# A change to a kernel

A Trainium2 kernel in raw Bass. Each change is traced through the code before it is run; then its result is given, and at the end why.

## The inputs

From the reference program:

~~~python
kernel_name = 'mk_adaln_d1_jaxref_r8_563a82'
_drawn_inputs = setup_inputs
def setup_inputs(seed: int=0):
    np.random.seed(seed)
    _w = jnp.asarray
    def _L0_attn_setup():
        import jax, jax.numpy as jnp
        import numpy as np
        D_HEAD = 64
        MASK_FILL = -1000000.0
        key = jax.random.key(seed)
        ks = jax.random.split(key, 5)
        batch, seq, d_model, n_heads, d_head = (4, 256, 128, 16, D_HEAD)
        bound_qkv = float(np.sqrt(6.0 / (d_model + n_heads * d_head)))
        bound_out = float(np.sqrt(6.0 / (d_head + n_heads * d_model)))
        return {'resid': jax.random.normal(ks[0], (batch, seq, d_model), dtype=jnp.float32), 'W_Q': jax.random.uniform(ks[1], (d_model, n_heads, d_head), jnp.float32, -bound_qkv, bound_qkv), 'W_K': jax.random.uniform(ks[2], (d_model, n_heads, d_head), jnp.float32, -bound_qkv, bound_qkv), 'W_V': jax.random.uniform(ks[3], (d_model, n_heads, d_head), jnp.float32, -bound_qkv, bound_qkv), 'W_out': jax.random.uniform(ks[4], (d_head, n_heads, d_model), jnp.float32, -bound_out, bound_out), 'b_out': jnp.zeros((d_model,), dtype=jnp.float32)}
    _L0_attn_in = _L0_attn_setup()
    def _L0_ffn_setup():
        import jax, jax.numpy as jnp
        import numpy as np
        from jax import lax
        D = 128
        H = 512
        E = 8
        TOPK = 2
        key = jax.random.key(seed)
        ks = jax.random.split(key, 7)
        s = 0.02
        return {'x': jax.random.normal(ks[0], (2, 256, D), dtype=jnp.float32), 'W1': jax.random.normal(ks[1], (E, D, H), dtype=jnp.float32) * s, 'b1': jnp.zeros((E, H), dtype=jnp.float32), 'W2': jax.random.normal(ks[2], (E, H, D), dtype=jnp.float32) * s, 'b2': jnp.zeros((E, D), dtype=jnp.float32), 'Wr': jax.random.normal(ks[3], (D, E), dtype=jnp.float32) * s, 'br': jnp.zeros((E,), dtype=jnp.float32)}
    _L0_ffn_in = _L0_ffn_setup()
    _L0_c = _w((lambda *s: np.random.randn(*s).astype(np.float32) * 0.05)(16, 128))
    _L0_wmod = _w((lambda *s: np.random.randn(*s).astype(np.float32) * 0.05)(128, 6 * 128) * 128 ** (-0.5))
    _d = {'L0_attn_resid': _L0_attn_in['resid'], 'L0_attn_W_Q': _L0_attn_in['W_Q'], 'L0_attn_W_K': _L0_attn_in['W_K'], 'L0_attn_W_V': _L0_attn_in['W_V'], 'L0_attn_W_out': _L0_attn_in['W_out'], 'L0_attn_b_out': _L0_attn_in['b_out'], 'L0_ffn_W1': _L0_ffn_in['W1'], 'L0_ffn_b1': _L0_ffn_in['b1'], 'L0_ffn_W2': _L0_ffn_in['W2'], 'L0_ffn_b2': _L0_ffn_in['b2'], 'L0_ffn_Wr': _L0_ffn_in['Wr'], 'L0_ffn_br': _L0_ffn_in['br'], 'L0_c': _L0_c, 'L0_wmod': _L0_wmod}
    _x0 = _d['L0_attn_resid']
    _d['L0_attn_resid'] = jax.random.normal(jax.random.fold_in(jax.random.key(seed), 1), (16, 512, 128), dtype=_x0.dtype)
    del _x0
    return _d
def setup_inputs(seed=0):
    import zlib
    import numpy as np
    out = dict(_drawn_inputs(seed))
    spreads = {'L0_attn_b_out': (0.0, 0.338),
     'L0_ffn_b1': (0.0, 0.8),
     'L0_ffn_b2': (0.0, 0.487),
     'L0_ffn_br': (0.0, 0.46)}
    factors = {'L0_attn_W_Q': 8.0,
     'L0_attn_W_K': 8.0,
     'L0_attn_W_V': 4.134,
     'L0_attn_W_out': 4.081,
     'L0_ffn_W1': 5.97,
     'L0_ffn_W2': 5.39,
     'L0_ffn_Wr': 3.655}
    for name, (base, spread) in spreads.items():
        noise = np.random.default_rng([zlib.crc32(name.encode()), seed]).standard_normal(out[name].shape)
        drawn = base * np.exp(spread * noise) if base else spread * noise
        out[name] = jnp.asarray(drawn.astype(out[name].dtype))
    for name, factor in factors.items():
        out[name] = (out[name] * factor).astype(out[name].dtype)
    return out
~~~

## The kernel

This version passes the check below. Parts that the changes do not touch are left out, as marked.

~~~python
from contextlib import ExitStack
import concourse.bass as bass
from concourse import mybir
F32 = mybir.dt.float32
F32R = mybir.dt.float32r
ALU = mybir.AluOpType
ACT = mybir.ActivationFunctionType
AX = mybir.AxisListType
ds = bass.ds
P = 128
EPS = 1e-5
NEG = -1e30
# ... lines 13 to 16 left out
ROW_AT = {3: 0, 2: 512, 0: 896, 1: 1024}
# ... lines 18 to 27 left out
def adaln_moe_kernel(nc, resid, W_Q, W_K, W_V, W_out, b_out, W1, b1, W2, b2, Wr, br, c_in, wmod, out):
    B, S, D = resid.shape
    NH, DH = W_Q.shape[1], W_Q.shape[2]
    E, _, H = W1.shape
    NT = S // P
    NP = NH // 2
    HC = H // P
    QK = NH * DH
    SCALE = float(DH) ** -0.5
    assert D == P and S == 512 and DH == 64 and NP == 8 and E == 8 and HC == 4 and B >= 3
    with ExitStack() as ctx:
        def sb(name, shape, dt=F32, at=ctx):
            return at.enter_context(nc.sbuf_tensor(name, shape, dt))
        def sem(name):
            return ctx.enter_context(nc.semaphore(name))
        banks = ctx.enter_context(nc.psum_tensor("banks", [P, 8, 512], F32))
        q_bank, k_bank = banks[:, 0, :], banks[:, 1, :]
        s_banks = [banks[:, 2 + i, :] for i in range(4)]
        z_bank, g_bank = banks[:, 6, :], banks[:, 7, :]
        T_BANK = [g_bank, s_banks[0], z_bank, g_bank, s_banks[1]]
        S_BANK = [s_banks[0:2], s_banks[2:4], [z_bank, g_bank]]
        x_all = sb("x_all", [P, B * NT, D])
        ident = sb("ident", [P, P])
        mod_cols = sb("mod_cols", [P, 6, B])
# ... lines 52 to 54 left out
        b1_cols = sb("b1_cols", [P, E * HC])
        b2_cols = sb("b2_cols", [P, E])
        wr_sb = sb("wr_sb", [D, E])
# ... lines 58 to 62 left out
        xn = sb("xn", [P, NT, D])
# ... lines 64 to 83 left out
        with ExitStack() as pa:
            def sa(name, shape, dt=F32):
                return sb(name, shape, dt, pa)
            wq = [sa("wq_hi", [P, QK], F32R), sa("wq_lo", [P, QK], F32R)]
            wk = [sa("wk_hi", [P, QK], F32R), sa("wk_lo", [P, QK], F32R)]
            wv = [sa("wv_hi", [P, QK], F32R), sa("wv_lo", [P, QK], F32R)]
# ... lines 90 to 93 left out
            wo = [sa("wo_hi", [P, NP, D], F32R), sa("wo_lo", [P, NP, D], F32R)]
# ... lines 95 to 97 left out
            mask_w = sa("mask_w", [P, 512])
            z_hi = sa("z_hi", [P, NP, S], F32R)
            z_lo = sa("z_lo", [P, NP, S], F32R)
            v_sb = sa("v_sb", [P, NT, QK])
            probs = sa("probs", [P, 2, 2, HEAD_COLS])
        with ExitStack() as pb:
            def sbb(name, shape, dt=F32):
                return sb(name, shape, dt, pb)
            assert QK == 2 * H and H == S and H == HC * D and 2 * HEAD_COLS == 5 * H
            w1_hi = sbb("w1_hi", [P, E, H], F32R)
            w1_lo = sbb("w1_lo", [P, E, H], F32R)
            w2_hi = sbb("w2_hi", [P, E, HC, D], F32R)
            w2_lo = sbb("w2_lo", [P, E, HC, D], F32R)
            hidden = sbb("hidden", [P, 2, HC, S])
            hid_lo = sbb("hid_lo", [P, 2, HC, S], F32R)
            hid_hi = sbb("hid_hi", [P, 2, HC, S], F32R)
# ... lines 114 to 118 left out
            h_hi = sa("h_hi", [P, S], F32R)
            h_lo = sa("h_lo", [P, S], F32R)
# ... lines 121 to 124 left out
            raw_w = [v_sb[:, i, :] for i in range(3)]
            raw_wo = hidden[:, 1, 2:4, :].rearrange("p c s -> p (c s)")
            zv = probs[:, 1, :, :].rearrange("p b n -> p (b n)")
            wmod_sb = zv[:, 0:6 * D]
            c_rows = zv[0:B, 1024:1024 + D]
            b1_rows = zv[0:E * HC, 1152:1152 + P]
            b2_rows = zv[0:E, 1600:1600 + D]
# ... lines 132 to 135 left out
            silu_c = zv[:, 1408:1408 + B]
            g_sign = [hidden[:, 1, 1, 0:B], hidden[:, 1, 1, 32:32 + B]]
            g_mag = [hidden[:, 1, 1, 64:64 + B], hidden[:, 1, 1, 96:96 + B]]
            flat_w = [tuple(w[:, :] for w in pair_w) for pair_w in (wq, wk, wv)]
# ... lines 140 to 153 left out
            y_result = sa("y_result", [P, NT, D])
# ... lines 155 to 162 left out
                return tuple(w[:, e, :, :].rearrange("p c d -> p (c d)") for w in (w2_hi, w2_lo))
            def raw_of(layer, e):
                return w_raw[:, e, :]
            def expert(b, e):
                return E * b + e
            load_expert = [[sem(f"load_w{layer}_{e}") for e in range(E)] for layer in (1, 2)]
            w_hi_ok, w_split_dve = sem("w_hi_ok"), sem("w_split_dve")
            def wait_split(engine, layer, e):
                engine.wait_ge(w_split_dve, E * (layer - 1) + e + 1)
            def wait_rounded(engine, layer, e):
                engine.wait_ge(w_hi_ok, E * (layer - 1) + e + 1)
            r_stat, r_mv, r_eps, r_rstd, r_xn = (sem(f"r_{n}") for n in ("stat", "mv", "eps", "rstd", "xn"))
            r_T_ps, r_full, r_hi, r_lo = (sem(f"r_{n}") for n in ("T_ps", "full", "hi", "lo"))
            r_logit_ps, r_shift, r_exp, r_w, r_wT_ps, r_wT = (
                sem(f"r_{n}") for n in ("logit_ps", "shift", "exp", "w", "wT_ps", "wT"))
            w_written = sem("w_written")
            w_laid = [sem(f"w_laid_{e}") for e in range(E)]
            r_chain = sem("r_chain")
            hid_ps, hid, hid_hi_act, hid_hi_dve, hid_lo_ok = (
                sem(n) for n in ("hid_ps", "hid", "hid_hi_act", "hid_hi_dve", "hid_lo_ok"))
            y_ps, y_weighted, y_summed, y_gated, out_ps = (
                sem(n) for n in ("y_ps", "y_weighted", "y_summed", "y_gated", "out_ps"))
            y_out, stored = sem("y_out"), sem("stored")
# ... lines 186 to 191 stand in the diff
            pool_zero = sem("pool_zero")
            pool_const = sem("pool_const")
            c_ps, b_ps = sem("c_ps"), sem("b_ps")
            exp_c = sem("exp_c")
            dve_chain = sem("dve_chain")
            c_ok = sem("c_ok")
            silu_ok = sem("silu_ok")
            mod_ok = sem("mod_ok")
            mod_ps = sem("mod_ps")
            gates_ok = sem("gates_ok")
            b_ok = sem("b_ok")
            w_split = sem("w_split")
            first_rounded = sem("first_rounded")
            first_split = sem("first_split")
            qk_ps = sem("qk_ps")
            s_ps = sem("s_ps")
            t_ps = sem("t_ps")
            z_ps = sem("z_ps")
            v_ps = sem("v_ps")
            lnT_ps = sem("lnT_ps")
            o_ps = sem("o_ps")
            oT_ps = sem("oT_ps")
            q_hi = sem("q_hi")
# ... lines 215 to 219 left out
            h_rounded = sem("h_rounded")
# ... lines 221 to 223 left out
            k_lo = sem("k_lo")
            t_dve = sem("t_dve")
            s_masked = sem("s_masked")
            rden = sem("rden")
            z_done = sem("z_done")
            ln_stat = sem("ln_stat")
            ln_mv = sem("ln_mv")
            ln_xn = sem("ln_xn")
            h_rest = sem("h_rest")
            o_gated = sem("o_gated")
            x_mid = sem("x_mid")
            p_norm = sem("p_norm")
            ln_eps = sem("ln_eps")
            ln_rstd = sem("ln_rstd")
            with nc.Block() as block:
                @block.sync
                def _(sp):
                    def body(b, first, last):
                        if not last:
                            sp.wait_ge(x_in, 16 * b + 16)
                            sp.dma_start(x_all[:, ds((b + 1) * NT, NT), :],
                                         resid[ds(b + 1, 1)].rearrange("b (t p) d -> p (b t) d", p=P))\
                                .then_inc(x_in, 16)
# ... lines 247 to 256 stand in the diff
                    def load_second(e):
                        wait_split(sp, 1, e)
                        sp.dma_start(raw_of(2, e).rearrange("p (c d) -> p c d", c=HC),
                                     W2[e].rearrange("(c p) d -> p c d", p=P)).then_inc(load_expert[1][e], 16)
                    def lay_weights(b, first):
                        sp.wait_ge(r_wT, b + 1)
                        sp.dma_start(w_kept[ds(b, 1)].rearrange("b e (t p) -> t e (b p)", p=P), w_T[:, :])\
                            .then_inc(w_written, 16)
                        sp.wait_ge(w_written, 16 * (b + 1))
                        for e in range(E):
                            if not first:
                                sp.wait_ge(y_weighted, expert(b - 1, e) + 1)
                            sp.dma_start(w_rows[:, e, :], w_kept[ds(b, 1), e, :].rearrange("b s -> (b s)").partition_broadcast(P))\
                                .then_inc(w_laid[e], 16)
                    def store(b):
                        sp.wait_ge(y_out, b + 1)
                        sp.dma_start(out[ds(b, 1)].rearrange("b (t p) d -> p (b t) d", p=P), y_result[:, :, :])\
                            .then_inc(stored, 16)
                    load_second(0)
                    load_second(1)
                    lay_weights(0, True)
                    for e in range(2, E):
                        load_second(e)
# ... lines 280 to 284 left out
                    batches(sp, experts)
                    for half in range(2):
                        sp.wait_ge(y_out, B + half)
                        sp.dma_start(out[B - 1, half * 2 * P:(half + 1) * 2 * P].rearrange("(t p) d -> p t d", p=P),
                                     y_result[:, 2 * half:2 * half + 2, :]).then_inc(stored, 16)
                    sp.wait_ge(stored, 16 * (B + 1))
                @block.gpsimd
                def _(pool):
                    def inv_std(b):
                        wait_alone(pool, ln_mv, NT * b + NT)
                        pool.tensor_scalar(var_eps[:, :], meanvar[:, :, 1], EPS, 1.0, ALU.add, ALU.mult)\
# ... lines 296 to 298 left out
                    pool.memset(ident[:, :], 0.0).then_inc(pool_zero, 1)
                    pool.memset(mask_w[:, :], 0.0).then_inc(pool_zero, 1)
                    pool.memset(neg_half[:, :], -0.5).then_inc(pool_const, 1)
                    pool.wait_ge(pool_zero, 2)
                    pool.affine_select(out=ident[:, :], in_=ident[:, :], compare_op=ALU.not_equal, fill=1.0,
                                       base=0, pattern=[[-1, P]], channel_multiplier=1).then_inc(pool_const, 1)
                    pool.affine_select(out=mask_w[:, 384:512], in_=mask_w[:, 384:512], compare_op=ALU.is_ge,
# ... lines 306 to 310 left out
                    for half in range(2):
                        pool.dma_start(raw_wo[half * DH:(half + 1) * DH, :].rearrange("p (n d) -> p n d", n=NP),
                                       wo_v[half]).then_inc(load_w[3], 16)
# ... lines 314 to 317 left out
                    def router_inv_std(b):
                        wait_alone(pool, r_mv, NT * b + NT)
                        pool.tensor_scalar(var_eps[:, :], meanvar[:, :, 1], EPS, 1.0, ALU.add, ALU.mult).then_inc(r_eps, 1)
# ... lines 321 to 324 left out
                    def add_expert(b, e):
# ... lines 326 to 328 left out
                        pool.tensor_tensor(acc[:, :], acc[:, :], y_w[:, :], ALU.add).then_inc(y_summed, 1)
# ... lines 330 to 355 left out
                def _(pe):
# ... lines 357 to 360 left out
                    h_cols = (h_hi[:, :], h_lo[:, :])
                    def project_q(b, p):
                        pe.wait_ge(h_rest, b + 1)
                        if not isinstance(b, int) or b > 0 or p > 0:
                            pe.wait_ge(q_lo, pair(1, b, p))
                        cols = slice(p * P, (p + 1) * P)
                        split_product(q_bank, (wq[0][:, cols], wq[1][:, cols]), h_cols).then_inc(qk_ps, 1)
                    def project_k(b, p):
                        if not isinstance(b, int) or b > 0 or p > 0:
                            pe.wait_ge(k_lo, pair(1, b, p))
                        cols = slice(p * P, (p + 1) * P)
                        split_product(k_bank, (wk[0][:, cols], wk[1][:, cols]), h_cols).then_inc(qk_ps, 1)
                    def h_transposes(b):
                        pe.wait_ge(ln_xn, NT * b + NT)
                        for t in range(NT):
                            mm = pe.transpose(s_banks[3][:, t * P:(t + 1) * P], xn[:, t, :], ident[:, :])
                        mm.then_inc(lnT_ps, 1)
                    def scores(b, p, u, begin, young):
# ... lines 379 to 388 left out
                        for r in UNITS[u]:
# ... lines 390 to 392 left out
                            for q, k, start, stop in ((q_hi2, k_hi2, True, False), (q_lo2, k_hi2, False, False),
                                                      (q_hi2, k_lo2, False, True)):
                                for h in range(2):
                                    own = slice(h * DH, (h + 1) * DH)
                                    mm = pe.matmul(S_BANK[u][h][:, at:at + n], q[own, p % 2, rows],
                                                   k[own, p % 2, 0:n], start=start, stop=stop)
                        mm.then_inc(s_ps, 1)
# ... lines 400 to 404 left out
                    def transposes(b, p, u, begin, step=None):
# ... lines 406 to 415 left out
                        for h, c, r, at in T_UNITS[u]:
                            src = ROW_AT[r] + c * P
                            mm = pe.transpose(T_BANK[u][:, at:at + P], probs[:, p % 2, h, src:src + P], ident[:, :])
                        mm.then_inc(t_ps, 1)
                    def weigh_values(b, p, step=None):
# ... lines 421 to 425 left out
                        for c in range(NT):
                            for h in range(2):
                                n = S - c * P
                                hc = (2 * p + h) * DH
                                mm = pe.matmul(z_bank[h * DH:(h + 1) * DH, c * P:S], v_sb[:, c, hc:hc + DH],
                                               probs_T[:, h, KEY_AT[c]:KEY_AT[c] + n], start=(c == 0), stop=(c == NT - 1))
                        mm.then_inc(z_ps, 1)
                    def values(b, p, n, i):
                        t, half = i % 4, (i // 4) % 2
                        if i == 8:
                            pe.wait_ge(h_rest, b + 2)
                        pe.wait_ge(s_masked, pair(8, b, p) + 8)
                        toks, cols = slice(t * P, (t + 1) * P), slice(half * 512, half * 512 + 512)
                        split_product(s_banks[2 + n], (h_hi[:, toks], h_lo[:, toks]),
                                      (wv[0][:, cols], wv[1][:, cols])).then_inc(v_ps, 1)
                    def project_out(b, half, masked):
                        pe.wait_ge(z_done, pair(1, b, 4 * half + 4))
                        pe.wait_ge(s_masked, masked)
                        for p in range(4 * half, 4 * half + 4):
                            begin, end = p == 4 * half, p == 4 * half + 3
                            pe.matmul(s_banks[3], wo[0][:, p, :], z_hi[:, p, :], start=begin, stop=False)
                            pe.matmul(s_banks[3], wo[1][:, p, :], z_hi[:, p, :], start=False, stop=False)
                            mm = pe.matmul(s_banks[3], wo[0][:, p, :], z_lo[:, p, :], start=False, stop=end)
                        mm.then_inc(o_ps, 1)
                    def attention_T(b, masked):
# ... lines 451 to 453 left out
                        for t in range(NT):
                            mm = pe.transpose(s_banks[3][:, t * P:(t + 1) * P], attn_T[:, t * P:(t + 1) * P], ident[:, :])
                        mm.then_inc(oT_ps, 1)
                    def norm_T(b, bank=hT_bank):
                        pe.wait_ge(r_xn, NT * b + NT)
                        for t in range(NT):
                            mm = pe.transpose(bank[:, t * P:(t + 1) * P], xn[:, t, :], ident[:, :])
                        mm.then_inc(r_T_ps, 1)
                    def router_logits(b, bank=logit_bank):
                        pe.wait_ge(r_full, b + 1)
                        for t in range(NT):
                            mm = pe.matmul(bank[:, t * E:(t + 1) * E], hf[:, t * P:(t + 1) * P],
                                           wr_sb[:, :], start=True, stop=True)
                        mm.then_inc(r_logit_ps, 1)
                    def weights_T(b, bank=wT_bank):
                        pe.wait_ge(r_w, b + 1)
                        pe.transpose(bank[0:NT * E, 0:P], w_now[:, :, :].rearrange("p t e -> p (t e)"), ident[:, :])\
                            .then_inc(r_wT_ps, 1)
                    def first_chunk(b, e, c, begin):
                        if not begin:
                            pe.wait_ge(hid, HC * expert(b, e - 1) + c + 1)
                        cols = slice(c * P, (c + 1) * P)
                        pe.matmul(banks[:, c, :], w1_hi[:, e, cols], h_hi[:, :], start=True, stop=False)
                        pe.matmul(banks[:, c, :], w1_lo[:, e, cols], h_hi[:, :], start=False, stop=False)
                        pe.matmul(banks[:, c, :], w1_hi[:, e, cols], h_lo[:, :], start=False, stop=True)\
                            .then_inc(hid_ps, 1)
                    def first_layer(b, e):
                        if e == 0:
                            pe.wait_ge(r_lo, b + 1)
                        for c in range(HC):
                            first_chunk(b, e, c, False)
                    def second_layer(b, e, young):
# ... lines 486 to 488 left out
                        for c in range(HC):
                            pe.wait_ge(hid_lo_ok, HC * expert(b, e) + c + 1)
# ... lines 491 to 493 left out
                            mm = pe.matmul(y_bank, w2_hi[:, e, c, :], lo, start=False, stop=(c == HC - 1))
                        mm.then_inc(y_ps, 1)
                    def sum_T(b):
                        pe.wait_ge(y_gated, b + 1)
                        for t in range(NT):
                            mm = pe.transpose(out_bank[:, t * P:(t + 1) * P], acc_gated[:, t * P:(t + 1) * P],
                                              ident[:, :])
                        mm.then_inc(out_ps, 1)
                    def body(b, first, last):
                        if not first:
                            values(b - 1, NP - 1, 0, 8)
                        for p in range(NP):
# ... lines 506 to 508 left out
                            if begin:
                                pe.wait_ge(b_ok, 1)
# ... lines 511 to 533 left out
                            if has_next:
                                project_q(*nxt)
                            if begin:
                                pe.wait_ge(w_split, 2)
                            if has_next:
                                project_k(*nxt)
# ... lines 540 to 549 left out
                            if p == 4 and not first:
                                attention_T(b - 1, pair(8, b, p) + 8)
                            if p == 5 and not last:
                                pe.wait_ge(s_masked, pair(8, b, p) + 8)
                                h_transposes(b + 1)
                            if p == 5 and last:
                                pe.wait_ge(s_masked, pair(8, b, p) + 8)
                                norm_T(0, s_banks[3])
                            if p == 7 and last:
                                pe.wait_ge(s_masked, pair(8, b, p) + 8)
                                router_logits(0, s_banks[2])
                            if not begin:
                                transposes(*prev, 2, young, (b, p))
                                transposes(*prev, 3, young, (b, p))
                                transposes(*prev, 4, young, (b, p))
                            if len(now) > 2:
                                pe.wait_ge(v_done, 1)
                                values(b, p, 1, now[2])
                                pe.wait_ge(v_done, 2)
                            if now and p < 7:
                                values(b, p, 0, now[-1])
                            if p == 2 and not first:
                                project_out(b - 1, 1, pair(8, b, p) + 8)
                            if first and p == 6:
# ... lines 574 to 596 stand in the diff
                    transposes(end, NP - 1, 0, False)
                    transposes(end, NP - 1, 1, False)
                    pe.wait_ge(r_lo, 1)
                    wait_split(pe, 1, 0)
                    first_chunk(0, 0, 0, True)
                    first_chunk(0, 0, 1, True)
                    transposes(end, NP - 1, 2, False)
                    transposes(end, NP - 1, 3, False)
                    transposes(end, NP - 1, 4, False)
                    pe.wait_ge(t_act, pair(2, end, NP - 1) + 1)
                    first_chunk(0, 0, 2, True)
                    pe.wait_ge(t_dve, pair(3, end, NP - 1) + 3)
                    first_chunk(0, 0, 3, True)
                    weigh_values(end, NP - 1)
                    weights_T(0, s_banks[2])
                    wait_split(pe, 1, 1)
                    first_chunk(0, 1, 0, False)
                    first_chunk(0, 1, 1, False)
                    project_out(end, 1, pair(8, end, NP))
                    first_chunk(0, 1, 2, False)
                    first_chunk(0, 1, 3, False)
                    attention_T(end, None)
                    def experts(b, first, last):
# ... lines 620 to 648 left out
                    for t in range(NT):
                        if t % 2 == 0:
                            pe.wait_ge(half_gated, t // 2 + 2)
                        mm = pe.transpose(banks[:, 6 + t // 2, t % 2 * P:(t % 2 + 1) * P], acc_gated[:, t * P:(t + 1) * P],
                                          ident[:, :])
                        if t % 2 == 1:
                            mm.then_inc(out_ps, 1)
                @block.scalar
                def _(act):
                    def h_evac(b):
                        act.wait_ge(lnT_ps, b + 1)
                        if not isinstance(b, int) or b > 0:
                            act.wait_ge(h_rest, b)
                        act.activation(hf[:, :], s_banks[3], ACT.Identity, bias=mod_cols[:, 0, ds(b, 1)],
                                       scale=mod_cols[:, 1, ds(b, 1)]).then_inc(h_full, 1)
                    def round_q(b, p, reused):
                        act.wait_ge(qk_ps, pair(2, b, p) + 1)
                        if reused:
                            act.wait_ge(s_ps, pair(3, b, p) - 3)
                        act.activation(q_hi2[:, p % 2, :], q_bank, ACT.Copy).then_inc(q_hi, 1)
                    def round_k(b, p):
                        act.wait_ge(qk_ps, pair(2, b, p) + 2)
                        act.activation(k_hi2[:, p % 2, :], k_bank, ACT.Copy).then_inc(k_hi, 1)
# ... lines 672 to 676 left out
                    def exponentials(b, p, h, u, rows=None):
                        for i, r in enumerate(UNITS[u]):
# ... lines 679 to 684 left out
                                           accum_out=denom[:, p % 2, col:col + 1]).then_inc(p_exp, 1)
                    def round_h(b):
                        act.wait_ge(h_full, b + 1)
                        if not isinstance(b, int) or b > 0:
                            act.wait_ge(qk_ps, pair(2, b, 0))
                        act.activation(h_hi[:, :], hf[:, :], ACT.Copy).then_inc(h_rounded, 1)
                    def round_z(b, p):
                        act.wait_ge(z_ps, pair(1, b, p) + 1)
                        act.activation(z_hi[:, p, :], z_bank, ACT.Copy).then_inc(z_rounded, 1)
                    def half_out(b):
                        act.wait_ge(o_ps, 2 * b + 1)
                        if not isinstance(b, int) or b > 0:
                            act.wait_ge(o_gated, b)
                        act.activation(o_part[:, :], s_banks[3], ACT.Identity, bias=bo_gated[:, ds(b, 1)],
                                       scale=gate_cols[:, 0, ds(b, 1)]).then_inc(o_half, 1)
                    def values_out(b, n, i):
                        cols = slice((i // 4) % 2 * 512, (i // 4) % 2 * 512 + 512)
                        act.wait_ge(v_ps, 8 * b + i + 1)
                        act.activation(v_sb[:, i % 4, cols], s_banks[2 + n], ACT.Copy).then_inc(v_done, 1)
                    def round_weights(i):
                        (hi, lo), raw, load = flat_w[i], (raw_w + [raw_wo])[i], load_w[i]
                        begin = P if i < 2 else 0
                        act.wait_ge(load, 32 if i == 3 else 16)
# ... lines 708 to 726 stand in the diff
                        act.wait_ge(r_T_ps, b + 1)
                        if not isinstance(b, int) or b > 0:
                            act.wait_ge(r_lo, b)
                        else:
                            act.wait_ge(h_rest, B)
                        act.activation(hf[:, :], bank, ACT.Identity, bias=mod_cols[:, 3, ds(b, 1)],
                                       scale=mod_cols[:, 4, ds(b, 1)]).then_inc(r_full, 1)
                    def logit_exp(b):
                        act.wait_ge(r_shift, b + 1)
                        act.activation(expd[:, :, :], shifted[:, :, :], ACT.Exp).then_inc(r_exp, 1)
                    def router_round_h(b):
                        act.wait_ge(r_full, b + 1)
                        if not isinstance(b, int) or b > 0:
                            act.wait_ge(hid_ps, HC * expert(b, 0))
                        else:
                            act.wait_ge(qk_ps, 2 * NP * B)
                        act.activation(h_hi[:, :], hf[:, :], ACT.Copy).then_inc(r_hi, 1)
                    def weights_out(b, bank=wT_bank):
                        act.wait_ge(r_wT_ps, b + 1)
                        if not isinstance(b, int) or b > 0:
                            act.wait_ge(w_written, 16 * b)
                        act.activation(w_T[:, :], bank[0:NT * E, 0:P], ACT.Copy).then_inc(r_wT, 1)
                    def gate_sum(b):
# ... lines 750 to 757 left out
                    def hidden_chunk(b, e, c, young):
                        act.wait_ge(hid_ps, HC * expert(b, e) + c + 1)
                        if not young:
                            act.wait_ge(hid_lo_ok, HC * expert(b, e - 2) + c + 1)
                        act.activation(hidden[:, e % 2, c, :], banks[:, c, :], ACT.Gelu,
                                       bias=b1_cols[:, e * HC + c:e * HC + c + 1]).then_inc(hid, 1)
                    def round_chunk(b, e, c, young):
                        act.wait_ge(hid, HC * expert(b, e) + c + 1)
# ... lines 766 to 768 left out
                    def body(b, first, last):
                        for p in range(NP):
# ... lines 771 to 802 left out
                            if p == 5 and last:
                                router_h_evac(0, s_banks[3])
# ... lines 805 to 825 left out
                    weights_out(0, s_banks[2])
# ... lines 827 to 862 left out
                def _(dve):
# ... lines 864 to 871 left out
                    def ln_apply(b, tiles=range(NT)):
                        dve.wait_ge(ln_rstd, b + 1)
                        if not isinstance(b, int) or b > 0:
                            dve.wait_ge(lnT_ps, b)
                        for t in tiles:
                            dve.tensor_scalar(xn[:, t, :], x_all[:, ds(b * NT + t, 1), :].rearrange("p a d -> p (a d)"),
                                              meanvar[:, t, 0:1], rstd[:, t:t + 1], ALU.subtract, ALU.mult)\
                                .then_inc(ln_xn, 1)
                    def rest_h(b):
                        dve.wait_ge(h_rounded, b + 1)
                        dve.tensor_tensor(h_lo[:, :], hf[:, :], h_hi[:, :].bitcast(F32), ALU.subtract).then_inc(h_rest, 1)
                    def rest_q(b, p):
                        dve.wait_ge(q_hi, pair(1, b, p) + 1)
                        dve.tensor_tensor(q_lo2[:, p % 2, :], q_bank, q_hi2[:, p % 2, :].bitcast(F32),
                                          ALU.subtract).then_inc(q_lo, 1)
                    def rest_k(b, p):
                        dve.wait_ge(k_hi, pair(1, b, p) + 1)
                        dve.tensor_tensor(k_lo2[:, p % 2, :], k_bank, k_hi2[:, p % 2, :].bitcast(F32),
                                          ALU.subtract).then_inc(k_lo, 1)
                    def evac_T(b, p, u, begin):
# ... lines 892 to 894 left out
                        bank = T_BANK[u]
                        if u < 4:
                            dst, src = probs_T[:, u // 2, 0:512], bank
                        else:
                            dst, src = probs_T[:, :, 1024:1280], bank.rearrange("p (h n) -> p h n", h=2)
                        dve.tensor_copy(dst, src).then_inc(t_dve, 1)
                    def mask_and_max(b, p, h, u):
                        wait_alone(dve, s_ps, pair(3, b, p) + (2, 3, 1)[u])
                        for r in UNITS[u]:
                            at, n, col = ROW_AT[r], (r + 1) * P, ROW_IN_BANK[r]
                            dve.tensor_tensor_reduce(out=probs[:, p % 2, h, at:at + n],
                                                     in0=S_BANK[u][h][:, col:col + n],
                                                     in1=mask_w[:, 512 - n:512], scale=-SCALE, scalar=BIG,
                                                     op0=ALU.add, op1=ALU.min,
# ... lines 909 to 913 left out
                    def rest_z(b, p):
                        dve.wait_ge(z_rounded, pair(1, b, p) + 1)
                        dve.tensor_tensor(z_lo[:, p, :], z_bank, z_hi[:, p, :].bitcast(F32), ALU.subtract)\
                            .then_inc(z_done, 1)
                    def gate_attention(b):
# ... lines 919 to 922 left out
                        dve.scalar_tensor_tensor(out=attn_T[:, :], in0=s_banks[3], scalar=gate_cols[:, 0, ds(b, 1)],
                                                 in1=o_part[:, :], op0=ALU.mult, op1=ALU.add).then_inc(o_gated, 1)
                    def add_attention(b):
                        dve.wait_ge(oT_ps, b + 1)
                        xs = x_all[:, ds(b * NT, NT), :]
                        dve.tensor_tensor(xs, s_banks[3].rearrange("p (t d) -> p t d", t=NT), xs, ALU.add)\
                            .then_inc(x_mid, 1)
                    done = [0]
                    def link(ins):
                        done[0] += 1
                        ins.then_inc(dve_chain, 1)
                        dve.wait_ge(dve_chain, done[0])
# ... lines 935 to 938 left out
                    def split_weights(i):
                        (hi, lo), raw = flat_w[i], (raw_w + [raw_wo])[i]
                        begin = P if i < 2 else 0
                        dve.wait_ge(w_rounded, i + 1)
                        dve.tensor_tensor(lo[:, begin:QK], raw[:, begin:QK], hi[:, begin:QK].bitcast(F32), ALU.subtract)\
                            .then_inc(w_split, 1)
                    def split_first(i):
                        (hi, lo), raw = flat_w[i], raw_w[i]
                        dve.wait_ge(first_rounded, i + 1)
                        dve.tensor_tensor(lo[:, 0:P], raw[:, 0:P], hi[:, 0:P].bitcast(F32), ALU.subtract)\
                            .then_inc(first_split, 1)
                    def gate(g):
                        raw, sign, mag = mod_cols[:, (2, 5)[g], :], g_sign[g], g_mag[g]
                        link_alone(dve.tensor_scalar(sign, raw, 0.0, 2.0, ALU.is_ge, ALU.mult))
                        link_alone(dve.tensor_scalar(sign, sign, 1.0, None, ALU.subtract))
                        link_alone(dve.tensor_tensor(mag, raw, sign, ALU.mult))
                        dve.scalar_tensor_tensor(out=gate_cols[:, g, :], in0=mag, scalar=GATE_MIN, in1=sign,
                                                 op0=ALU.max, op1=ALU.mult).then_inc(gates_ok, 1)
                    def gate_bias():
                        dve.wait_ge(gates_ok, 1)
                        dve.wait_ge(load_kept, 48)
                        link(dve.tensor_scalar(bo_gated[:, :], gate_cols[:, 0, :], bo_col[:, :], None, ALU.mult))
                    dve.wait_ge(c_ps, 1)
                    dve.tensor_copy(c_cols, g_bank[:, 0:B]).then_inc(c_ok, 1)
                    dve.wait_ge(exp_c, 1)
                    link(dve.tensor_scalar(e1_c, e_c, 1.0, None, ALU.add))
                    link(dve.reciprocal(sig_c, e1_c))
# ... lines 966 to 986 stand in the diff
                    def router_link(b, ins):
                        links[0] += 1
                        ins.then_inc(r_chain, 1)
                        wait_alone(dve, r_chain, CHAIN * b + links[0])
                    def norm_stats(b):
                        links[0] = 0
                        if isinstance(b, int) and b == 0:
                            dve.wait_ge(x_mid, 1)
                        for t in range(NT):
                            dve.bn_stats(stats[:, t, :], tile_of(x_all, b, t)).then_inc(r_stat, 1)
                        for t in range(NT):
                            wait_alone(dve, r_stat, NT * b + t + 1)
                            dve.bn_aggr(meanvar[:, t, :], stats[:, t, :]).then_inc(r_mv, 1)
                    def norm_rows(b, tiles=range(NT)):
                        dve.wait_ge(r_rstd, b + 1)
                        if isinstance(b, int) and b == 0:
                            dve.wait_ge(lnT_ps, B)
                        for t in tiles:
                            dve.tensor_scalar(xn[:, t, :], tile_of(x_all, b, t), meanvar[:, t, 0:1], rstd[:, t:t + 1],
                                              ALU.subtract, ALU.mult).then_inc(r_xn, 1)
                    def router_rest_h(b):
                        dve.wait_ge(r_hi, b + 1)
                        dve.tensor_tensor(h_lo[:, :], hf[:, :], h_hi[:, :].bitcast(F32), ALU.subtract)\
                            .then_inc(r_lo, 1)
                    def choose(b, bank=logit_bank):
                        dve.wait_ge(r_logit_ps, b + 1)
                        router_link(b, dve.tensor_tensor(logits[:, :, :], bank.rearrange("p (t e) -> p t e", t=NT),
                                                  br_b[:, :].unsqueeze(1).broadcast_to([P, NT, E]), ALU.add))
# ... lines 1015 to 1020 left out
                    def weights(b):
                        dve.wait_ge(r_exp, b + 1)
                        router_link(b, dve.tensor_tensor(kept[:, :, :], expd[:, :, :], chosen[:, :, :], ALU.mult))
                        router_link(b, dve.tensor_reduce(w_sum[:, :], kept[:, :, :], AX.X, ALU.add))
# ... lines 1025 to 1032 left out
                    def rest_chunk(b, e, c, young):
# ... lines 1034 to 1036 left out
                        else:
                            dve.wait_ge(hid, HC * expert(b, e) + c + 1)
# ... lines 1039 to 1044 left out
                    def weigh_expert(b, e, begin):
# ... lines 1046 to 1051 left out
                        dve.scalar_tensor_tensor(out=acc[:, :] if e == 0 else y_w[:, :], in0=y_banks[e % 2],
                                                 scalar=b2_cols[:, e:e + 1], in1=w_rows[:, e, :],
                                                 op0=ALU.add, op1=ALU.mult).then_inc(y_weighted, 1)
                    def finish(b, begin):
# ... lines 1056 to 1058 left out
                        dve.tensor_tensor(y_result[:, :, :], out_bank.rearrange("p (t d) -> p t d", t=NT),
                                          x_all[:, ds(b * NT, NT), :], ALU.add).then_inc(y_out, 1)
# ... lines 1061 to 1115 left out
                    choose(0, s_banks[2][:, 0:NT * E])
# ... lines 1117 to 1126 left out
                    for c in range(HC):
# ... lines 1128 to 1130 left out
                    def experts(b, first, last):
                        for e in range(E):
# ... lines 1133 to 1135 left out
                            for c in range(HC):
# ... lines 1137 to 1159 left out
                    dve.scalar_tensor_tensor(out=acc_gated[:, :], in0=y_w[:, :], scalar=gate_cols[:, 1, B - 1:B],
                                             in1=acc_gated[:, :], op0=ALU.mult, op1=ALU.add).then_inc(half_gated, 1)
                    dve.wait_ge(y_ps, expert(B - 1, E - 1) + 1)
                    dve.wait_ge(w_laid[E - 1], 16 * B)
                    for half in range(2):
                        cols = slice(half * 2 * P, (half + 1) * 2 * P)
                        dve.scalar_tensor_tensor(out=acc[:, cols], in0=y_banks[(E - 1) % 2][:, cols],
                                                 scalar=b2_cols[:, E - 1:E], in1=w_rows[:, E - 1, cols],
                                                 op0=ALU.add, op1=ALU.mult).then_inc(half_weighed, 1)
                    dve.wait_ge(half_gated, 1)
                    for half in range(2):
                        cols = slice(half * 2 * P, (half + 1) * 2 * P)
                        dve.wait_ge(half_weighed, half + 1)
                        dve.scalar_tensor_tensor(out=acc_gated[:, cols], in0=acc[:, cols], scalar=gate_cols[:, 1, B - 1:B],
                                                 in1=acc_gated[:, cols], op0=ALU.mult, op1=ALU.add).then_inc(half_gated, 1)
                    dve.wait_ge(stored, 16 * (B - 1))
                    for half in range(2):
                        dve.wait_ge(out_ps, B + half)
                        dve.tensor_tensor(y_result[:, 2 * half:2 * half + 2, :],
                                          banks[:, 6 + half, 0:2 * P].rearrange("p (t d) -> p t d", t=2),
                                          x_all[:, (B - 1) * NT + 2 * half:(B - 1) * NT + 2 * half + 2, :], ALU.add)\
# ... lines 1181 to 1199 left out
~~~

## The check

Each version is built for the chip and then run in the instruction-level simulator with its race detector on. The run must end, and the outputs must be finite and agree with the reference within bounds. A version can fail by a data race, a semaphore race, a deadlock, NaN or inf, wrong values, a read of memory that it has not written, or a refusal by the build. The simulator fills memory that was never written with NaN and refuses most reads of bytes that still belong to an earlier tile.

## Change 1, to the kernel above

~~~diff
--- before.py
+++ after.py
@@ -186,6 +186,7 @@
             half_weighed, half_gated = sem("half_weighed"), sem("half_gated")
             load_c, load_b = sem("load_c"), sem("load_b")
             load_w = [sem(f"load_w_{n}") for n in "qkvo"]
+            load_first = [sem(f"load_first_{n}") for n in "qk"]
             w_rounded = sem("w_rounded")
             load_mod = sem("load_mod")
             load_kept = sem("load_kept")
@@ -247,10 +248,13 @@
                     sp.dma_start(c_rows, c_in).then_inc(load_c, 16)
                     sp.dma_start(x_all[:, 0:NT, :], resid[0].rearrange("(t p) d -> p t d", p=P)).then_inc(x_in, 16)
                     sp.dma_start(wmod_sb, wmod).then_inc(load_mod, 16)
-                    for dst, src, load in zip(raw_w, (W_Q, W_K, W_V), load_w):
-                        sp.dma_start(dst, src.rearrange("d h c -> d (h c)")).then_inc(load, 16)
+                    for i, src in enumerate((W_Q, W_K)):
+                        sp.dma_start(raw_w[i][:, 0:P], src.rearrange("d h c -> d (h c)")[:, 0:P]).then_inc(load_first[i], 16)
                     sp.dma_start(b1_rows, b1.rearrange("e (c p) -> (e c) p", p=P)).then_inc(load_b, 16)
                     sp.dma_start(b2_rows, b2).then_inc(load_b, 16)
+                    for i, src in enumerate((W_Q, W_K)):
+                        sp.dma_start(raw_w[i][:, P:QK], src.rearrange("d h c -> d (h c)")[:, P:QK]).then_inc(load_w[i], 16)
+                    sp.dma_start(raw_w[2], W_V.rearrange("d h c -> d (h c)")).then_inc(load_w[2], 16)
                     batches(sp, body)
                     for e in range(E):
                         sp.dma_start(raw_of(1, e), W1[e]).then_inc(load_expert[0][e], 16)
@@ -574,23 +578,41 @@
                                 pe.wait_ge(w_split, 4)
                             if p == 6:
                                 project_out(b, 0, pair(8, b, p) + 8)
+                    def keep_busy(n):
+                        for _ in range(n):
+                            pe.matmul(z_bank[:, 0:P], ident[:, :], mask_w[:, 384:512], start=True, stop=True)
                     pe.wait_ge(pool_const, 3)
                     pe.wait_ge(load_c, 16)
                     pe.transpose(g_bank[:, 0:B], c_rows, ident[0:B, 0:B]).then_inc(c_ps, 1)
                     pe.wait_ge(silu_ok, 1)
                     pe.wait_ge(load_mod, 16)
-                    for j in range(6):
-                        mm = pe.matmul(s_banks[0][:, j * B:(j + 1) * B], wmod_sb[:, j * D:(j + 1) * D], silu_c,
-                                       start=True, stop=True)
-                    mm.then_inc(mod_ps, 1)
-                    h_transposes(0)
+                    def modulation(js):
+                        for j in js:
+                            mm = pe.matmul(s_banks[0][:, j * B:(j + 1) * B], wmod_sb[:, j * D:(j + 1) * D], silu_c,
+                                           start=True, stop=True)
+                        mm.then_inc(mod_ps, 1)
+                    modulation((0, 1))
+                    modulation((2, 3))
+                    for t in range(NT):
+                        pe.wait_ge(ln_xn, t + 1)
+                        mm = pe.transpose(s_banks[3][:, t * P:(t + 1) * P], xn[:, t, :], ident[:, :])
+                    mm.then_inc(lnT_ps, 1)
+                    modulation((4, 5))
+                    keep_busy(2)
+                    pe.wait_ge(h_rounded, 1)
                     pe.wait_ge(first_split, 1)
-                    project_q(0, 0)
+                    pe.matmul(q_bank, wq[0][:, 0:P], h_hi[:, :], start=True, stop=False)
+                    pe.matmul(q_bank, wq[1][:, 0:P], h_hi[:, :], start=False, stop=False)
                     pe.wait_ge(first_split, 2)
-                    project_k(0, 0)
+                    pe.matmul(k_bank, wk[0][:, 0:P], h_hi[:, :], start=True, stop=False)
+                    pe.matmul(k_bank, wk[1][:, 0:P], h_hi[:, :], start=False, stop=False)
+                    pe.wait_ge(h_rest, 1)
+                    pe.matmul(q_bank, wq[0][:, 0:P], h_lo[:, :], start=False, stop=True).then_inc(qk_ps, 1)
+                    pe.matmul(k_bank, wk[0][:, 0:P], h_lo[:, :], start=False, stop=True).then_inc(qk_ps, 1)
                     pe.wait_ge(load_b, 32)
                     pe.transpose(g_bank[:, B:B + E * HC], b1_rows, ident[0:E * HC, 0:E * HC])
                     pe.transpose(g_bank[:, 64:64 + E], b2_rows, ident[0:E, 0:E]).then_inc(b_ps, 1)
+                    keep_busy(7)
                     end = B - 1
                     batches(pe, body)
                     weigh_values(end, NP - 2)
@@ -708,19 +730,19 @@
                         act.activation(hi[:, begin:QK], raw[:, begin:QK], ACT.Copy).then_inc(w_rounded, 1)
                     def round_first(i):
                         (hi, lo), raw = flat_w[i], raw_w[i]
-                        act.wait_ge(load_w[i], 16)
+                        act.wait_ge(load_first[i], 16)
                         act.activation(hi[:, 0:P], raw[:, 0:P], ACT.Copy).then_inc(first_rounded, 1)
                     act.wait_ge(c_ok, 1)
                     act.activation(e_c, c_cols, ACT.Exp, scale=-1.0).then_inc(exp_c, 1)
                     round_first(0)
+                    round_first(1)
                     act.wait_ge(mod_ok, 1)
                     h_evac(0)
                     round_h(0)
-                    round_first(1)
                     round_weights(0)
-                    round_weights(1)
                     round_q(0, 0, False)
                     round_k(0, 0)
+                    round_weights(1)
                     round_weights(2)
                     round_weights(3)
                     def router_h_evac(b, bank=hT_bank):
@@ -966,21 +988,23 @@
                     dve.wait_ge(c_ok, 1)
                     dve.tensor_tensor(silu_c, c_cols, sig_c, ALU.mult).then_inc(silu_ok, 1)
                     ln_stats(0)
+                    dve.wait_ge(mod_ps, 1)
+                    link(dve.tensor_copy(mod_cols[:, 0:2, :].rearrange("p j b -> p (j b)"), s_banks[0][:, 0:2 * B]))
+                    dve.tensor_scalar(mod_cols[:, 1, :], mod_cols[:, 1, :], 1.0, None, ALU.add).then_inc(mod_ok, 1)
                     ln_apply(0)
-                    dve.wait_ge(mod_ps, 1)
-                    link(dve.tensor_copy(mod_cols[:, :, :].rearrange("p j b -> p (j b)"), s_banks[0][:, 0:6 * B]))
+                    split_first(0)
+                    split_first(1)
+                    dve.wait_ge(mod_ps, 3)
+                    link(dve.tensor_copy(mod_cols[:, 2:6, :].rearrange("p j b -> p (j b)"), s_banks[0][:, 2 * B:6 * B]))
                     link(dve.tensor_scalar(mod_cols[:, 4, :], mod_cols[:, 4, :], 1.0, None, ALU.add))
-                    dve.tensor_scalar(mod_cols[:, 1, :], mod_cols[:, 1, :], 1.0, None, ALU.add).then_inc(mod_ok, 1)
-                    split_first(0)
                     rest_h(0)
-                    split_first(1)
                     split_weights(0)
+                    dve.wait_ge(b_ps, 1)
+                    dve.tensor_copy(b1_cols[:, :], g_bank[:, B:B + E * HC])
+                    dve.tensor_copy(b2_cols[:, :], g_bank[:, 64:64 + E]).then_inc(b_ok, 1)
                     rest_q(0, 0)
                     rest_k(0, 0)
                     split_weights(1)
-                    dve.wait_ge(b_ps, 1)
-                    dve.tensor_copy(b1_cols[:, :], g_bank[:, B:B + E * HC])
-                    dve.tensor_copy(b2_cols[:, :], g_bank[:, 64:64 + E]).then_inc(b_ok, 1)
                     split_weights(2)
                     CHAIN = 5 + NT
                     links = [0]
~~~

### Trace

1. The diff in order.
 - Semaphores: `load_first` (two) is added.
 - SP: W_Q and W_K are split into columns 0:128 (`load_first[i]`) and 128:1024 (`load_w[i]`). W_V goes whole to `load_w[2]`, and the b1/b2 loads sit between.
 - PE: `keep_busy` writes `z_bank` (bank 6). The modulation matmuls into `s_banks[0]` (bank 2) become three groups, each incrementing `mod_ps`. The first transposes wait per tile. The first Q/K products are interleaved in banks 0 and 1.
 - ACT: `round_first` waits `load_first`, and the rounding order changes.
 - DVE: `mod_cols` is copied in two parts (0:2 and 2:6), and `split_first`, `rest_h` and the bias copies move.

2. Loads. `raw_w[0][:, 0:P]` is 128 columns, signalled by `load_first[0]` at 16, and `round_first(0)` reads exactly 0:P. `round_weights(0)` begins at P and waits `load_w[0]` at 16, which the 128:1024 DMA gives. The two destinations are disjoint and each semaphore has one DMA. W_V stays at 16 on `load_w[2]`. `load_b` still waits for 32, the sum of its two DMAs. The loads close.

3. `keep_busy`. It reads `ident` and `mask_w[:, 384:512]`. Both affine_selects run on Pool, and PE waited `pool_const` 3 beforehand; the neg_half memset and two selects account for the three (the tail of the second select is left out). It writes 128 fp32 columns of bank 6. No engine other than PE has an access to bank 6 before the body, and the result is never read. Operands are fp32 in SBUF with output in PSUM, which is legal.

4. Does any wait cycle arise? PE does modulation(0,1), then (2,3), then waits `ln_xn` 1..4. DVE waits `mod_ps` 1, copies, raises `mod_ok`, then does `ln_apply(0)`, which gives `ln_xn` 4. PE raises `lnT_ps`, then modulation (4,5) raises `mod_ps` to 3.
 ACT does `round_first` 0 and 1, then `mod_ok`, `h_evac`, `round_h`, giving `h_rounded` 1. DVE does `split_first` 0 and 1, waits `mod_ps` 3, then `rest_h`.
 PE finishes Q and K, and `qk_ps` is 2. ACT does `round_weights(0)`, `round_q`, `round_k`, then `round_weights(1)`. DVE does `split_weights(0)` (`w_rounded` 1), waits `b_ps`, then `rest_q`, `rest_k`, `split_weights(1)`. PE raises `b_ps` after the products with no wait on DVE beyond `h_rest`. No cycle is seen.

5. The Q/K products. Bank 0 gets start=True, then two start=False matmuls; bank 1 the same. The groups interleave but occupy different banks, so neither start clears the other's bits. `h_hi` is covered by `h_rounded` 1, `wq[1]` by `first_split` 1, `wk[1]` by `first_split` 2, `h_lo` by `h_rest` 1. The first `qk_ps` increment is Q, the second K, matching `round_q` (1) and `round_k` (2). Sums match hi·hi + lo·hi + hi·lo. Correct.

6. `mod_cols`. `h_evac(0)` reads columns 0 and 1 after `mod_ok`. The first copy is linked before the +1 on column 1, and that +1 carries the increment. The later DVE write touches 2:6, so ACT's reads do not overlap it. Column 4's +1 is linked too, and `router_h_evac` comes far later through DVE's `r_xn`. This closes.

7. The modulation bank. PE writes bank 2 columns 0:32 (B = 16), the last matmul raising `mod_ps` to 1:
 `modulation((0, 1))`
 `modulation((2, 3))`
 There is no wait between the two. The second group writes columns 32:64 of the same bank over all 128 partitions. DVE, once `mod_ps` is 1, runs `tensor_copy(mod_cols[:, 0:2, :]..., s_banks[0][:, 0:2 * B])`, reading bank 2 over all 128 partitions.
 What orders that read against the matmuls for j = 2 and 3? DVE's wait asks for 1, not 2, and PE waits for nothing from DVE before them. Bytes are disjoint, 0:32 against 32:64. The Trainium skill (PSUM page) states that a TensorE write and a VectorE read of one bank and quadrant at once collide even on disjoint columns, that hardware does not arbitrate, and that PSUM is to be guarded by bank × quadrant. The pair is unordered.

8. Could it be ordered in effect? DVE may be late because of `ln_stats(0)`, but x was queued before wmod on SP and PE needs wmod, so DVE may well be waiting already at `mod_ps`. The j = 2 matmul directly follows j = 1 on PE, so the overlap window is real. Before the change, one wait after all six matmuls left no PE write pending in bank 2.

9. The third group. `modulation((4, 5))` follows `ln_xn` 4 on PE. DVE's `ln_apply(0)` comes after `link(...)` has waited for the copy's completion, so this group is ordered after the first copy. The second copy waits `mod_ps` 3, when no PE write to bank 2 is pending. Only the (2, 3) group is loose.

10. Remaining banks. `s_banks[3]` is read by ACT in `h_evac` after `lnT_ps`; the next PE use is after `h_rest`. `g_bank` gets the bias transposes after `silu_ok`, hence after the c copy; both DVE copies follow `b_ps`, and PE waits `b_ok` in the body. Bank 2's next PE writer comes after `h_rest` 1, which DVE raises after the linked second copy.

11. The earlier `b_ok`. It now precedes `split_weights(1)`. `project_k` of the next pair still waits `w_split` 2; what guards `project_q(0, 1)` for `split_weights(0)` is in lines left out and is not judged.

12. Weighing. Values, counts and waits close. The fault found is step 7: PE writing bank 2 for j = 2, 3 while DVE reads bank 2 for j = 0, 1, with no ordering edge. The kernel's last output transposes use two separate banks, one per half, consistent with bank exclusivity. The forecast is a PSUM bank conflict early in the prologue; the doubt is whether the detector judges disjoint columns by bank.

Verdict before the run: it fails with a data race (chance of passing: 27 in 100).

### Result

The version failed with a data race.

~~~text
PsumBankConflict: PSUM bank conflict (core 0): DVE READ(banks) and the earlier PE WRITE(banks) both use PSUM bank 2, partitions 0-31, and nothing orders them: the earlier instruction is PE instruction #5 and engine DVE is only synchronized with PE instructions through #3.
Prior Instruction I-715 :  PE Matmult out=[dt.float32@banks_set+1072:[[4096, 128], [1, 16]]] in=[dt.float32@probs_set+3968:[[5120, 128], [1, 16]], dt.float32@probs_set+2944:[[5120, 128], [1, 128]]] start_tensor_calc=True stop_tensor_calc=True tile_size=(128, 128) tile_position=(0, 0)  update:S[mod_ps]++1
Current Instruction I-5783 : DVE TensorCopy wait:S[mod_ps]>=1 out=[dt.float32@mod_cols_set:[[96, 128], [1, 32]]] in=[dt.float32@banks_set+1024:[[4096, 128], [1, 32]]]  update:S[dve_chain]++1
Prior Instruction Traceback:
  File
~~~

## Trying a fix

Step 7 found it: PE instruction #5, output `banks_set+1072`, is j = 3 of `modulation((2, 3))`; DVE's copy, waiting `mod_ps` at 1, covers PE only through #3. Both use bank 2. That group must follow the copy; after the `ln_xn` waits it does.

~~~diff
--- before.py
+++ after.py
@@ -593,9 +593,9 @@
                         mm.then_inc(mod_ps, 1)
                     modulation((0, 1))
-                    modulation((2, 3))
                     for t in range(NT):
                         pe.wait_ge(ln_xn, t + 1)
                         mm = pe.transpose(s_banks[3][:, t * P:(t + 1) * P], xn[:, t, :], ident[:, :])
                     mm.then_inc(lnT_ps, 1)
+                    modulation((2, 3))
                     modulation((4, 5))
                     keep_busy(2)
~~~

The linked copy completes before `ln_apply(0)` can raise `ln_xn`, so both later groups follow the read of bank 2. `mod_ps` still reaches 3 before the second copy, and the first wait needs only the first group, so no cycle arises. The early split, the first products and `keep_busy` remain unchanged. A second fault behind the early stop, perhaps in left-out lines, is the main risk; the printed orderings make a pass likely. Chance of passing: 86 in 100.

The patched version passed the check.

The run confirms that holding `modulation((2, 3))` behind the `ln_xn` waits ends the conflict; it does not show behaviour on a chip, as the patched version was not run on one. The patch cures the fault and keeps three groups, but gives up issuing the (2, 3) group ahead of the first transposes. Writing that group to a bank not being read, and copying it from there, would keep that freedom.

## Why change 1 failed

The rule that decides the case is to guard PSUM by bank × quadrant, not by address; it comes from the Trainium skill's PSUM page, and the check's message applies it. Before the change, one wait after all six matmuls protected the copy. That page says that overlapping accesses raise `PSUM_COLLISION` and mostly give the reader wrong data, so a chip is harmed whenever the two overlap in time; that was not run.

The trace in hindsight. The forecast was right, and step 7 decided it. Step 11 leaves a side point unjudged that the printed lines settle: the printed `project_q` waits for `q_lo`, which `rest_q(0, 0)` raises, and DVE issues that after `split_weights(0)`, so `project_q(0, 1)` is guarded for `split_weights(0)`. Step 7 is too broad where it says that PE waits for nothing from DVE before those matmuls: PE waits for `silu_ok`, but DVE raises it before the copy, so the pair stays unordered. The result settles the doubt in step 12 whether the detector judges disjoint columns by bank: it does. Step 9's finding that only the (2, 3) group is loose fits the message, and the patched version, which moves only that group, passed. Step 3 took its third `pool_const` increment from a tail left out; the patched version keeps that part unchanged and passed, so the wait for 3 is met. Step 8's timing rests on queue order on SP, which is not completion order, and it is worded as a possibility.

To carry over. When a batch of matmuls into one PSUM bank is split so that a reader on another engine starts after the first part, check that the later parts write another bank or quadrants that are not being read, or wait for that read; disjoint columns do not help.
